# A change to a kernel

A Trainium2 kernel in Tile for eight cores. Each change is traced through the code before it is run; then its result is given, and at the end why.

## The inputs

From the reference program:

~~~python
kernel_name = 'mk_seq_postln_d1_jaxref_r4_8d1ddb'
~~~

The reference program's inputs, by name, type and shape, before any split over the cores:

~~~text
L0_attn_x: bfloat16 [4, 1024, 512]
L0_attn_Wq: bfloat16 [512, 1024]
L0_attn_Wk: bfloat16 [512, 256]
L0_attn_Wv: bfloat16 [512, 256]
L0_attn_Wo: bfloat16 [1024, 512]
L0_attn_lambda_q1: bfloat16 [32]
L0_attn_lambda_k1: bfloat16 [32]
L0_attn_lambda_q2: bfloat16 [32]
L0_attn_lambda_k2: bfloat16 [32]
L0_attn_gn_w: bfloat16 [1024]
L0_attn_gn_b: bfloat16 [1024]
L0_ffn_W_up: bfloat16 [2048, 512]
L0_ffn_W_gate: bfloat16 [2048, 512]
L0_ffn_W_down: bfloat16 [512, 2048]
~~~

## The kernel

This version passes the check below.

~~~python
import math
import ml_dtypes
import numpy as np
import concourse.bass as bass
import concourse.tile as tile
from concourse import mybir
from concourse.replica_groups import PhysicalAddress, get_dma_mask_from_physical, logical_to_physical_core_id
BF = mybir.dt.bfloat16
F32 = mybir.dt.float32
I32 = mybir.dt.int32
ACT = mybir.ActivationFunctionType
ALU = mybir.AluOpType
AX = mybir.AxisListType
ENG = mybir.EngineType
GROUP = [list(range(8))]
T = 1024
SCALE = 1.0 / math.sqrt(32.0)
LIMIT = 70.0
def input_shard_spec():
    j = ("core_b", "hbm")
    r = ("core_a", "core_b", "hbm")
    return {
        "L0_attn_Wq": (None, j),
        "L0_attn_Wk": (None, j),
        "L0_attn_Wv": (None, j),
        "L0_attn_gn_w": (j,),
        "L0_attn_gn_b": (j,),
        "L0_ffn_W_up": (r, None),
        "L0_ffn_W_gate": (r, None),
        "L0_ffn_W_down": (None, r),
    }
def _tables():
    d = np.arange(128) % 32
    inv = 1.0 / 10000.0 ** ((d // 2) * 2 / 32.0)
    ang = inv[:, None] * np.arange(T)[None, :]
    cossin = np.concatenate([np.cos(ang), np.sin(ang)], axis=1)
    rot = np.zeros((128, 128), np.float32)
    for p in range(0, 128, 2):
        rot[p + 1, p] = -1.0
        rot[p, p + 1] = 1.0
    ident = np.eye(128, dtype=np.float32)
    blk = np.kron(np.eye(2), np.ones((64, 64))).astype(np.float32) / 64.0
    heads = np.kron(np.eye(4), np.ones((32, 1)))
    sel = np.zeros((128, 3, 12), np.float32)
    for n in range(3):
        sel[:, n, 4 * n : 4 * n + 4] = heads
    bf = ml_dtypes.bfloat16
    return cossin.astype(bf), np.concatenate([rot, ident, sel.reshape(128, 36)], axis=1).astype(bf), blk
class Slots:
    def tile(self, *a, **k):
        return self.pool.tile(*a, **k)
class Two:
    def __init__(self, pool):
        self.pool, self.order, self.held = pool, ["m0", "m1"], set()
        self.used, self.step = {}, 0
    def free(self):
        for t in self.order:
            if t not in self.held:
                return t, self.used.get(t) == self.step
        return None, True
    def tile(self, shape, dtype, tag=None, name=None, hold=False):
        t, _ = self.free()
        self.order.remove(t)
        self.order.append(t)
        self.used[t] = self.step
        if hold:
            self.held.add(t)
        tile = self.pool.tile(shape, dtype, tag=t, name=name)
        self.last = t
        return tile
    def close(self, t):
        self.held.discard(t)
        self.used[t] = self.step
def kernel(tc, ins, outs):
    nc = tc.nc
    x = ins["L0_attn_x"]
    out = outs[0]
    cossin_np, rotid_np, blk_np = _tables()
    cs_d = nc.inline_tensor(cossin_np, name="cs_tab")
    ri_d = nc.inline_tensor(rotid_np, name="ri_tab")
    bo_d = nc.inline_tensor(blk_np, name="bo_tab")
    with (
        tc.tile_pool(name="const", bufs=1) as cp,
        tc.tile_pool(name="big", bufs=5) as bp,
        tc.tile_pool(name="work", bufs=2) as wp,
        tc.tile_pool(name="psM", bufs=1, space=bass.MemoryType.PSUM) as psM_,
        tc.manual_schedule(engines={ENG.PE, ENG.Activation, ENG.Pool, ENG.DVE}),
    ):
        pid = nc.sync.partition_id()
        psS = Slots()
        psM = Two(psM_)
        xt = [bp.tile([128, 8, 512], BF, tag="big", name=f"x{b}") for b in range(2)]
        xsrc = [x[bass.ds((pid // 4) * 2 + b, 1), :, :].rearrange("o (n p) d -> p (o n) d", p=128) for b in range(2)]
        cs_src = cs_d[:, :].rearrange("p (c t) -> p c t", c=2)
        rotid = cp.tile([128, 292], BF, name="rotid")
        rot = rotid[:, 0:128]
        ident = rotid[:, 128:256]
        sel = rotid[:, 256:292].rearrange("p (n m) -> p n m", n=3)
        wk1 = cp.tile([128, 4, 64], BF, name="wk1")
        wq = cp.tile([128, 4, 256], BF, name="wq")
        wv = cp.tile([128, 4, 64], BF, name="wv")
        cs = cp.tile([128, 2, T], BF, name="cs")
        wnat = bp.tile([128, 4, 1024], BF, tag="big", name="wnat")
        wu_n = wnat[:, 0, :].rearrange("p (n d) -> p n d", n=2)
        wg_n = wnat[:, 1, :].rearrange("p (n d) -> p n d", n=2)
        wd_n = wnat[:, 2, :].rearrange("p (n d) -> p n d", n=4)
        lam4 = cp.tile([128, 4, 32], BF, name="lam4")
        gnwb = cp.tile([128, 2, 2], BF, name="gnwb")
        bones = cp.tile([128, 128], F32, name="bones")
        wo = cp.tile([128, 8, 512], BF, name="wo")
        xres = cp.tile([128, 4, 512], BF, name="xres")
        nc.scalar.dma_start(out=rotid[:], in_=ri_d[:, :])
        nc.scalar.dma_start(out=wk1[:], in_=ins["L0_attn_Wk"][:, :].rearrange("(k p) f -> p k f", p=128))
        nc.scalar.dma_start(out=wq[:], in_=ins["L0_attn_Wq"][:, :].rearrange("(k p) f -> p k f", p=128))
        def load_x(b, n0):
            for n in range(n0, n0 + 4, 2):
                nc.sync.dma_start(out=xt[b][:, n : n + 2, :], in_=xsrc[b][:, n : n + 2, :])
        load_x(0, 0)
        nc.sync.dma_start(out=cs[:, :, 0:512], in_=cs_src[:, :, 0:512])
        nc.sync.dma_start(out=wv[:], in_=ins["L0_attn_Wv"][:, :].rearrange("(k p) f -> p k f", p=128))
        load_x(0, 4)
        nc.sync.dma_start(out=cs[:, :, 512:T], in_=cs_src[:, :, 512:T])
        for n, k in enumerate(("q1", "k1", "q2", "k2")):
            nc.sync.dma_start(out=lam4[:, n, :], in_=ins["L0_attn_lambda_" + k][None, :].to_broadcast([128, 32]))
        nc.sync.dma_start(out=wu_n, in_=ins["L0_ffn_W_up"][:, :].rearrange("(n p) d -> p n d", p=128))
        nc.sync.dma_start(out=wg_n, in_=ins["L0_ffn_W_gate"][:, :].rearrange("(n p) d -> p n d", p=128))
        nc.sync.dma_start(out=wd_n, in_=ins["L0_ffn_W_down"][:, :].rearrange("(n p) e -> p n e", p=128))
        load_x(1, 0)
        load_x(1, 4)
        nc.sync.dma_start(out=gnwb[:, 0, :], in_=ins["L0_attn_gn_w"][:].rearrange("(b p) -> p b", p=128))
        nc.sync.dma_start(out=gnwb[:, 1, :], in_=ins["L0_attn_gn_b"][:].rearrange("(b p) -> p b", p=128))
        nc.sync.dma_start(out=bones[:], in_=bo_d[:, :])
        nc.sync.dma_start(out=wo[:], in_=ins["L0_attn_Wo"][:, :].rearrange("(k p) d -> p k d", p=128))
        nc.sync.dma_start(out=xres[:], in_=x[:, bass.ds(pid * 128, 128), :].rearrange("b p d -> p b d"))
        warm = cp.tile([128, 512], BF, name="warm")
        nc.vector.memset(warm[:], 0.0)
        vaug = [cp.tile([128, 8, 65], BF, name=f"va{b}") for b in range(2)]
        neghalf = cp.tile([128, 2], F32, name="neghalf")
        nc.gpsimd.memset(neghalf[:], -0.5)
        for b in range(2):
            nc.gpsimd.memset(vaug[b][:, :, 64:65], 1.0)
        onesf = cp.tile([128, 128], F32, name="onesf")
        nc.gpsimd.memset(onesf[:], 1.0 / (2048 * 512))
        tri = cp.tile([128, 128], BF, name="tri")
        nc.gpsimd.memset(tri[:], 1.0)
        nc.gpsimd.affine_select(out=tri[:], in_=tri[:], pattern=[[1, 128]], compare_op=ALU.is_ge, fill=0.0, base=0, channel_multiplier=-1)
        ones12 = cp.tile([12, 128], F32, name="ones12")
        nc.gpsimd.memset(ones12[:], 1.0)
        wk = cp.tile([128, 4, 2, 64], BF, name="wk")
        for c in range(2):
            nc.vector.tensor_copy(out=wk[:, :, c, :], in_=wk1[:])
        qk = [cp.tile([128, 3, T], BF, name=f"qr{b}") for b in range(2)]
        OTs = [bp.tile([128, 2, T], BF, tag="OT", bufs=2, name=f"OT{b}") for b in range(2)]
        peak = [cp.tile([12, 2], F32, name=f"peak{b}") for b in range(2)]
        keys = [cp.tile([128, T], BF, name="keys0")[:], cs[:, 0, :]]
        flags = [cp.tile([1, 1], I32, name=f"flag{b}") for b in range(2)]
        class Project:
            def __init__(self, b):
                self.b = b
                self.xT = bp.tile([128, 4, T], BF, tag="big", name=f"xT{b}")
                self.state = {}
            def xpose(self, n, act=False):
                b = self.b
                pt = psM.tile([128, 2, 4, 128], BF, tag="m", name=f"pt{b}_{n}")
                for a in range(2):
                    for k in range(4):
                        nc.tensor.transpose(pt[:, a, k, :], xt[b][:, n + a, k * 128 : (k + 1) * 128], ident)
                dst = self.xT[:, :, n * 128 : (n + 2) * 128].rearrange("p k (a c) -> p a k c", a=2)
                if act:
                    nc.scalar.copy(out=dst, in_=pt[:])
                else:
                    nc.vector.tensor_copy(out=dst, in_=pt[:])
            def proj(self, h, blk, dense=False):
                b = self.b
                if dense:
                    pp = psS.tile([128, 2, 512], F32, tag="S", name=f"pp{b}{h}{blk}")
                    dst, rdst = pp[:, 0, :], pp[:, 1, :]
                else:
                    pp = psM.tile([128, 512], F32, tag="m", name=f"pp{b}{h}{blk}")
                    dst, rdst = pp[:], None
                for k in range(4):
                    w = wk[:, k, :, :] if blk == 2 else wq[:, k, blk * 128 : (blk + 1) * 128]
                    nc.tensor.matmul(dst, lhsT=w, rhs=self.xT[:, k, h * 512 : (h + 1) * 512], start=(k == 0), stop=(k == 3))
                qs = wp.tile([128, 512], BF, tag="qs", bufs=3, name=f"qs{b}{h}{blk}")
                if dense:
                    nc.scalar.copy(out=qs[:], in_=dst)
                else:
                    nc.vector.tensor_copy(out=qs[:], in_=dst)
                t1 = wp.tile([128, 512], BF, tag="t1", name=f"t1{b}{h}{blk}")
                eng = nc.vector if blk == 2 and dense else nc.gpsimd
                eng.tensor_tensor(out=t1[:], in0=qs[:], in1=cs[:, 0, h * 512 : h * 512 + 512], op=ALU.mult)
                sq = self.squares(h)[:, blk, :]
                if dense and blk == 1:
                    nc.scalar.activation(out=sq, in_=qs[:], func=ACT.Square)
                else:
                    nc.vector.tensor_tensor(out=sq, in0=qs[:], in1=qs[:], op=ALU.mult)
                self.state[h, blk] = (qs, t1, rdst)
            def rope(self, h, blk):
                b, qr = self.b, qk[self.b]
                qs, t1, pr = self.state.pop((h, blk))
                if pr is None:
                    prt = psM.tile([128, 512], F32, tag="m", name=f"pr{b}{h}{blk}")
                    pr = prt[:]
                nc.tensor.matmul(pr, lhsT=rot, rhs=qs[:], start=True, stop=True)
                t2 = wp.tile([128, 512], BF, tag="t2", name=f"t2{b}{h}{blk}")
                nc.vector.tensor_tensor(out=t2[:], in0=pr, in1=cs[:, 1, h * 512 : h * 512 + 512], op=ALU.mult)
                nc.vector.tensor_tensor(out=qr[:, blk, h * 512 : (h + 1) * 512], in0=t1[:], in1=t2[:], op=ALU.add)
            def squares(self, h):
                return OTs[1 if self.b else h][:].rearrange("p a (c t) -> p (a c) t", c=2)
            def norms(self, h):
                b = self.b
                pn = psM.tile([12, 512], F32, tag="m", name=f"pn{b}{h}")
                for n in range(3):
                    nc.tensor.matmul(pn[:], lhsT=sel[:, n, :], rhs=self.squares(h)[:, n, :], start=(n == 0), stop=(n == 2))
                nc.vector.tensor_reduce(out=peak[b][:, h : h + 1], in_=pn[:], axis=AX.X, op=ALU.max)
            def suspects(self):
                b = self.b
                self.bad = bad = cp.tile([12, 2], F32, name=f"bad{b}")
                nc.vector.tensor_scalar(out=bad[:], in0=peak[b][:], scalar1=LIMIT / SCALE, scalar2=None, op0=ALU.is_gt)
            def verdict(self):
                b = self.b
                pb = psM.tile([128, 2], F32, tag="m", name=f"pb{b}")
                nc.tensor.matmul(pb[:], lhsT=ones12[:], rhs=self.bad[:], start=True, stop=True)
                tot = cp.tile([128, 1], F32, name=f"tot{b}")
                nc.vector.tensor_reduce(out=tot[:], in_=pb[:], axis=AX.X, op=ALU.add)
                good = cp.tile([128, 1], F32, name=f"good{b}")
                nc.vector.tensor_scalar(out=good[:], in0=tot[:], scalar1=0.5, scalar2=None, op0=ALU.is_lt)
                nc.vector.tensor_scalar(out=keys[b], in0=qk[b][:, 2, :], scalar1=good[:, 0:1], scalar2=None, op0=ALU.mult)
                nc.vector.tensor_copy(out=flags[b][:], in_=tot[0:1, :])
            def vproj(self, h):
                b = self.b
                pv = psM.tile([128, 4, 64], F32, tag="m", name=f"pv{b}{h}")
                for n in range(4):
                    for k in range(4):
                        nc.tensor.matmul(pv[:, n, :], lhsT=self.xT[:, k, (4 * h + n) * 128 : (4 * h + n + 1) * 128], rhs=wv[:, k, :], start=(n == 0 and k == 0), stop=(k == 3), skip_group_check=True)
                nc.vector.tensor_copy(out=vaug[b][:, 4 * h : 4 * h + 4, 0:64], in_=pv[:])
            def dense(self):
                if self.b == 0:
                    self.xpose(0)
                    self.xpose(2, act=True)
                self.proj(0, 2, True)
                self.proj(0, 0, True)
                self.rope(0, 2)
                self.xpose(4)
                if self.b == 1:
                    P0.suspects()
                self.proj(0, 1, True)
                self.rope(0, 0)
                self.xpose(6, act=True)
                if self.b == 1:
                    P0.verdict()
                self.vproj(0)
                self.rope(0, 1)
                self.norms(0)
                if self.b == 1:
                    return
                self.proj(1, 2, True)
                self.proj(1, 0, True)
                self.rope(1, 2)
                P1.xpose(0)
                ternary_abs(0)
                self.proj(1, 1, True)
                self.rope(1, 0)
                P1.xpose(2, act=True)
                ternary_abs(1)
                self.vproj(1)
                self.rope(1, 1)
                self.norms(1)
                ternary_abs(2)
            def half_units(self, h):
                u = [lambda: self.vproj(h)]
                for blk in (2, 0, 1):
                    u += [lambda blk=blk: self.proj(h, blk), lambda blk=blk: self.rope(h, blk)]
                return u
        W = {}
        W["part"] = cp.tile([128, 3], F32, name="wpart")
        def ternary_abs(n):
            nc.scalar.activation(out=wnat[:, 3, :], in_=wnat[:, n, :], func=ACT.Abs, accum_out=W["part"][:, n : n + 1])
        def ternary_gather():
            allp = cp.tile([128, 8, 3], F32, name="allp")
            with tc.collective(replica_groups=GROUP, shared_outs=[allp[:]], sems=1) as cc:
                (s0,) = cc.sems
                inc = cc.remote_dma_broadcast_einops(allp[:], W["part"][:], remote_sem=s0, repeat="R p f -> S p R f")
                cc.wait_inc(s0, inc, acquire=[allp[:]])
            W["allp"] = allp
        def ternary_scale():
            tot = cp.tile([128, 3], F32, name="wtot")
            nc.vector.tensor_reduce(out=tot[:], in_=W["allp"][:].rearrange("p r f -> p f r"), axis=AX.X, op=ALU.add)
            pw = psM.tile([128, 512], F32, tag="m", name="pw")
            nc.tensor.matmul(pw[:, 0:3], lhsT=onesf[:], rhs=tot[:], start=True, stop=True)
            sc = cp.tile([128, 3], F32, name="wsc")
            nc.vector.tensor_scalar(out=sc[:], in0=pw[:, 0:3], scalar1=1e-8, scalar2=None, op0=ALU.add)
            th = cp.tile([128, 2, 3], F32, name="wth")
            nc.vector.tensor_scalar(out=th[:, 0, :], in0=sc[:], scalar1=0.5, scalar2=None, op0=ALU.mult)
            nc.vector.tensor_scalar(out=th[:, 1, :], in0=sc[:], scalar1=-0.5, scalar2=None, op0=ALU.mult)
            ssum = cp.tile([128, 1], F32, name="ssum")
            nc.vector.tensor_tensor(out=ssum[:], in0=sc[:, 1:2], in1=sc[:, 2:3], op=ALU.mult)
            nc.vector.tensor_tensor(out=ssum[:], in0=ssum[:], in1=th[:, 0, 0:1], op=ALU.mult)
            W["th"], W["ssum"] = th, ssum
            W["wsend"] = bp.tile([128, 3072], BF, tag="big", name="wsend")
        def ternary_quant(n, half):
            sl = slice(half * 512, half * 512 + 512)
            w, c, th = wnat[:, n, sl], wnat[:, 3, sl], W["th"]
            nc.vector.tensor_scalar(out=c, in0=w, scalar1=th[:, 0, n : n + 1], scalar2=None, op0=ALU.is_gt)
            nc.vector.tensor_scalar(out=w, in0=w, scalar1=th[:, 1, n : n + 1], scalar2=-1.0, op0=ALU.is_ge, op1=ALU.add)
            nc.gpsimd.tensor_tensor(out=w, in0=w, in1=c, op=ALU.add)
        def ternary_pose(n):
            tq = wnat[:, n, :]
            na, nb = (2, 4) if n < 2 else (4, 2)
            ws = W["wsend"][:, n * 1024 : (n + 1) * 1024].rearrange("p (k a c) -> p a k c", k=nb, a=na)
            pt = psM.tile([128, na, nb, 128], BF, tag="m", name=f"wtp{n}")
            for i in range(na):
                for k in range(nb):
                    s = (i * nb + k) * 128
                    nc.tensor.transpose(pt[:, i, k, :], tq[:, s : s + 128], ident)
            nc.vector.tensor_copy(out=ws, in_=pt[:])
        def ternary_send():
            wall = cp.tile([128, 8, 3072], BF, name="wall")
            with tc.collective(replica_groups=GROUP, shared_outs=[wall[:]], sems=1) as cc:
                (s0,) = cc.sems
                inc = cc.remote_dma_broadcast_einops(wall[:], W["wsend"][:], remote_sem=s0, repeat="R p f -> S p R f")
                cc.wait_inc(s0, inc, acquire=[wall[:]])
            W["wall"] = wall
        bst = [cp.tile([128, 2, 4, 6], F32, name=f"bst{b}") for b in range(2)]
        rls = [cp.tile([128, 16, 4], F32, name=f"rl{b}") for b in range(2)]
        Os = {}
        late, lazy = [], []
        seen = [set(), set()]
        quads = []
        for b in range(2):
            for i in range(7, 3, -1):
                for blk in range(2):
                    for ii in (i, 7 - i):
                        quads += [(b, ii, blk, j) for j in range(ii + 1)]
        quartets = [quads[n : n + 4] for n in range(0, len(quads), 4)]
        NS = len(quads) // 3
        HALF = NS // 2
        LAG = 2
        Stile, etile, accs = {}, {}, {}
        def scores(u, warmup=False):
            S = psS.tile([128, 3, 4, 128], F32, tag="S", name=f"S{u}")
            if warmup:
                nc.tensor.matmul(S[:, 0, :, :].rearrange("p q t -> p (q t)"), lhsT=warm[:, 0:128], rhs=warm[:], start=True, stop=True)
            for q in range(4):
                for s in range(3):
                    k, rg = divmod(3 * u + s, 4)
                    b, i, blk, j = quartets[k][q]
                    qr = qk[b]
                    ps = slice(rg * 32, rg * 32 + 32)
                    nc.tensor.matmul(
                        S[:, s, q, :],
                        lhsT=keys[b][ps, j * 128 : (j + 1) * 128],
                        rhs=qr[ps, blk, i * 128 : (i + 1) * 128],
                        start=True, stop=True, skip_group_check=True,
                    )
            Stile[u] = S
        def exps(u):
            e = wp.tile([128, 3, 4, 128], BF, tag="e", bufs=5, name=f"e{u}")
            nc.scalar.activation(out=e[:].rearrange("p s q t -> p (s q t)"), in_=Stile.pop(u)[:].rearrange("p s q t -> p (s q t)"), func=ACT.Exp, scale=SCALE)
            etile[u] = e
        def mask(u):
            for k in range(3 * u // 4, (3 * u + 2) // 4 + 1):
                s0, s1 = max(4 * k - 3 * u, 0), min(4 * k + 4 - 3 * u, 3)
                for q, (b, i, blk, j) in enumerate(quartets[k]):
                    if j == i:
                        dg = etile[u][:, s0:s1, q, :]
                        nc.vector.tensor_tensor(out=dg, in0=dg, in1=tri[:, None, :].to_broadcast([128, s1 - s0, 128]), op=ALU.mult)
        def av(n, step):
            k, q = divmod(n, 4)
            b, i, blk, j = quartets[k][q]
            if j == 0:
                t, busy = psM.free()
                if t is None or (busy and ready(n) >= step - LAG):
                    return False
                accs[b, i, blk] = psM.tile([128, 4, 65], F32, hold=True, name=f"acc{b}{i}{blk}"), psM.last
            acc, t = accs[b, i, blk]
            for m in range(4):
                u, s = divmod(4 * k + m, 3)
                nc.tensor.matmul(
                    acc[:, m, :], lhsT=etile[u][:, s, q, :], rhs=vaug[b][:, j, :],
                    start=(j == 0 and m == 0), stop=(j == i), skip_group_check=True,
                )
            if j == i:
                psM.close(t)
                finish_block(b, i, blk, acc)
                if blk == 1:
                    late.append((step + 2, b, lambda: transpose_O(b, i)))
            return True
        def ready(n):
            return (4 * (n // 4) + 3) // 3
        def finish_block(b, i, blk, acc):
            if blk == 0:
                Os[b, i] = wp.tile([128, 2, 128], BF, tag="O", bufs=4, name=f"O{b}{i}")
            O = Os[b, i]
            rl = rls[b][:, 2 * i + blk, :]
            ac = wp.tile([128, 4, 65], F32, tag="ac", bufs=4, name=f"ac{b}{i}{blk}")
            nc.vector.tensor_copy(out=ac[:], in_=acc[:])
            nc.vector.reciprocal(out=rl, in_=ac[:, :, 64])
            cf = wp.tile([128, 4], F32, tag="cf", bufs=4, name=f"cf{b}{i}{blk}")
            nc.vector.tensor_tensor(out=cf[:], in0=rl, in1=lamrow[:], op=ALU.mult)
            nrm = wp.tile([128, 2, 2, 64], F32, tag="nrm", bufs=3, name=f"nrm{b}{i}{blk}")
            nc.gpsimd.tensor_tensor(out=nrm[:].rearrange("p a m f -> p (a m) f"), in0=ac[:, :, 0:64], in1=cf[:, :, None].to_broadcast([128, 4, 64]), op=ALU.mult)
            nc.gpsimd.tensor_tensor(out=O[:, blk, :].rearrange("p (a f) -> p a f", a=2), in0=nrm[:, :, 0, :], in1=nrm[:, :, 1, :], op=ALU.add)
        def transpose_O(b, i):
            O, OT = Os.pop((b, i)), OTs[b]
            po = psM.tile([128, 2, 128], BF, tag="m", name=f"po{b}{i}")
            for blk in range(2):
                nc.tensor.transpose(po[:, blk, :], O[:, blk, :], ident)
            nc.vector.tensor_copy(out=OT[:, :, i * 128 : (i + 1) * 128], in_=po[:])
            seen[b].add(i)
            q = i // 2
            if 2 * q in seen[b] and 2 * q + 1 in seen[b]:
                for blk in range(2):
                    lazy.append(lambda blk=blk: nc.vector.bn_stats(out=bst[b][:, blk, q, :], in_=OT[:, blk, q * 256 : (q + 1) * 256]))
        def guard(b):
            flag = flags[b]
            rv = nc.values_load(flag[0:1, 0:1], skip_runtime_bounds_check_because="only compared with zero")
            with tc.If(rv > 0):
                exact_attention(b)
        def exact_attention(b):
            qr, va, OT = qk[b], vaug[b], OTs[b]
            qflat = qr[:].rearrange("p c t -> p (c t)")
            OTflat = OT[:].rearrange("p c t -> p (c t)")
            sx = bp.tile([128, T], F32, tag="big", name=f"xs{b}")
            xe = bp.tile([128, 2, T], BF, tag="big", name=f"xe{b}")
            msk = bp.tile([128, 2 * T], F32, tag="big", name=f"xk{b}")
            mx = wp.tile([128, 1], F32, tag="xm", bufs=1, name=f"xm{b}")
            rl = wp.tile([128, 4], F32, tag="xrl", bufs=1, name=f"xrl{b}")
            nrm = wp.tile([128, 2, 2, 64], F32, tag="nrm", bufs=3, name=f"xn{b}")
            O = wp.tile([128, 128], BF, tag="xO", bufs=1, name=f"xO{b}")
            qsel = wp.tile([128, 128], BF, tag="xq", bufs=1, name=f"xq{b}")
            nc.gpsimd.memset(msk[:], 0.0)
            nc.gpsimd.affine_select(out=msk[:], in_=msk[:], pattern=[[-1, 2 * T]], compare_op=ALU.is_ge, fill=-3.0e38, base=T, channel_multiplier=1)
            with tc.For_i(0, 2) as blk:
                with tc.For_i(0, 8) as i:
                    acc = psM.tile([128, 4, 65], F32, hold=True, name=f"xacc{b}")
                    tacc = psM.last
                    nc.vector.tensor_copy(out=qsel[:], in_=qflat[:, bass.ds(blk * T + i * 128, 128)])
                    for rg in range(4):
                        ps = slice(rg * 32, rg * 32 + 32)
                        for h in range(2):
                            Sx = psM.tile([128, 512], F32, tag="m", name=f"xS{b}{rg}{h}")
                            nc.tensor.matmul(Sx[:], lhsT=qsel[ps, :], rhs=qr[ps, 2, h * 512 : (h + 1) * 512], start=True, stop=True)
                            nc.vector.tensor_tensor(out=sx[:, h * 512 : (h + 1) * 512], in0=Sx[:], in1=msk[:, bass.ds(T - i * 128 + h * 512, 512)], op=ALU.add)
                        nc.vector.tensor_reduce(out=mx[:], in_=sx[:], axis=AX.X, op=ALU.max)
                        nc.vector.tensor_scalar(out=sx[:], in0=sx[:], scalar1=mx[:, 0:1], scalar2=None, op0=ALU.subtract)
                        nc.scalar.activation(out=xe[:, 0, :], in_=sx[:], func=ACT.Exp, scale=SCALE)
                        pt = psM.tile([128, 8, 128], BF, tag="m", name=f"xp{b}{rg}")
                        for j in range(8):
                            nc.tensor.transpose(pt[:, j, :], xe[:, 0, j * 128 : (j + 1) * 128], ident)
                        nc.vector.tensor_copy(out=xe[:, 1, :], in_=pt[:].rearrange("p a b -> p (a b)"))
                        for j in range(8):
                            nc.tensor.matmul(acc[:, rg, :], lhsT=xe[:, 1, j * 128 : (j + 1) * 128], rhs=va[:, j, :], start=(rg == 0 and j == 0), stop=(j == 7), skip_group_check=True)
                    nc.vector.reciprocal(out=rl[:], in_=acc[:, :, 64])
                    nc.vector.tensor_tensor(out=nrm[:].rearrange("p a m f -> p (a m) f"), in0=acc[:, :, 0:64], in1=rl[:, :, None].to_broadcast([128, 4, 64]), op=ALU.mult)
                    nc.vector.scalar_tensor_tensor(
                        out=O[:].rearrange("p (a f) -> p a f", a=2),
                        in0=nrm[:, :, 1, :], scalar=nlam[:, 0:1], in1=nrm[:, :, 0, :], op0=ALU.mult, op1=ALU.add,
                    )
                    psM.close(tacc)
                    po = psM.tile([128, 128], BF, tag="m", name=f"xpo{b}")
                    nc.tensor.transpose(po[:], O[:], ident)
                    nc.vector.tensor_copy(out=OTflat[:, bass.ds(blk * T + i * 128, 128)], in_=po[:])
            for q in range(4):
                for blk in range(2):
                    nc.vector.bn_stats(out=bst[b][:, blk, q, :], in_=OT[:, blk, q * 256 : (q + 1) * 256])
        def group_norm_a(b):
            mv = cp.tile([128, 2, 2], F32, name=f"mv{b}")
            for blk in range(2):
                nc.vector.bn_aggr(out=mv[:, blk, :], in_=bst[b][:, blk, :, :].rearrange("p a b -> p (a b)"))
            sq = cp.tile([128, 2, 1], F32, name=f"sq{b}")
            nc.vector.tensor_tensor(out=sq[:], in0=mv[:, :, 0:1], in1=mv[:, :, 0:1], op=ALU.mult)
            nc.vector.tensor_tensor(out=mv[:, :, 1:2], in0=mv[:, :, 1:2], in1=sq[:], op=ALU.add)
            W["mv", b] = mv
        def group_norm_b(b):
            mv, OT = W["mv", b], OTs[b]
            pg = psM.tile([128, 512], F32, tag="m", name=f"pg{b}")
            nc.tensor.matmul(pg[:, 0:4], lhsT=bones[:], rhs=mv[:].rearrange("p a b -> p (a b)"), start=True, stop=True)
            gs = cp.tile([128, 2, 2], F32, name=f"gs{b}")
            nc.vector.tensor_copy(out=gs[:].rearrange("p a b -> p (a b)"), in_=pg[:, 0:4])
            gv = cp.tile([128, 2], F32, name=f"gv{b}")
            nc.vector.tensor_tensor(out=gv[:], in0=gs[:, :, 0], in1=gs[:, :, 0], op=ALU.mult)
            nc.vector.tensor_tensor(out=gv[:], in0=gs[:, :, 1], in1=gv[:], op=ALU.subtract)
            nc.vector.tensor_scalar(out=gv[:], in0=gv[:], scalar1=1e-5, scalar2=None, op0=ALU.add)
            nc.gpsimd.tensor_tensor(out=gv[:], in0=gv[:], in1=neghalf[:], op=ALU.pow)
            ga = cp.tile([128, 2], F32, name=f"ga{b}")
            nc.vector.tensor_tensor(out=ga[:], in0=gv[:], in1=gn08[:, 0, :], op=ALU.mult)
            gc = cp.tile([128, 2], F32, name=f"gc{b}")
            nc.vector.tensor_tensor(out=gc[:], in0=gs[:, :, 0], in1=ga[:], op=ALU.mult)
            nc.vector.tensor_tensor(out=gc[:], in0=gn08[:, 1, :], in1=gc[:], op=ALU.subtract)
            snd = bp.tile([128, 8, 256], BF, tag="snd", bufs=1, name=f"snd{b}")
            for blk in range(2):
                nc.vector.tensor_scalar(
                    out=snd[:, :, blk * 128 : (blk + 1) * 128],
                    in0=OT[:, blk, :].rearrange("p (r t) -> p r t", r=8),
                    scalar1=ga[:, blk : blk + 1], scalar2=gc[:, blk : blk + 1], op0=ALU.mult, op1=ALU.add,
                )
            W["snd", b] = snd
        def norm_send(b):
            snd = W["snd", b]
            rcv = cp.tile([128, 8, 256], BF, name=f"rcv{b}")
            col = tc.collective(replica_groups=GROUP, shared_outs=[rcv[:]], sems=1)
            cc = col.__enter__()
            (s0,) = cc.sems
            inc = cc.remote_dma_broadcast_einops(rcv[:], snd[:], remote_sem=s0, rearrange="R p S f -> S p R f")
            rcvs[b] = rcv
            def arrive():
                cc.wait_inc(s0, inc, acquire=[rcv[:]])
                col.__exit__(None, None, None)
            return arrive
        rcvs = {}
        def layernorm(u, o, nm):
            st = wp.tile([128, 6], F32, tag="lnst", bufs=3, name=f"lnst{nm}")
            nc.vector.bn_stats(out=st[:], in_=u)
            mv = wp.tile([128, 2], F32, tag="lnmv", bufs=3, name=f"lnmv{nm}")
            nc.vector.bn_aggr(out=mv[:], in_=st[:])
            rs = wp.tile([128, 1], F32, tag="lnrs", bufs=3, name=f"lnrs{nm}")
            nc.vector.tensor_scalar(out=rs[:], in0=mv[:, 1:2], scalar1=1e-5, scalar2=None, op0=ALU.add)
            nc.gpsimd.tensor_tensor(out=rs[:], in0=rs[:], in1=neghalf[:, 0:1], op=ALU.pow)
            return lambda: nc.vector.tensor_scalar(out=o, in0=u, scalar1=mv[:, 0:1], scalar2=rs[:, 0:1], op0=ALU.subtract, op1=ALU.mult)
        class Ffn:
            open, ln = False, None
            def __init__(self, b):
                self.b = b
                self.x1 = cp.tile([128, 2, 512], BF, name=f"x1{b}")
                self.x1T = cp.tile([128, 4, 256], BF, name=f"x1T{b}")
                self.hid = None
                self.y2 = cp.tile([128, 2, 512], BF, name=f"y2{b}")
                self.oall = {}
            def wo(self, g, k0, n):
                b, rcv = self.b, rcvs[self.b]
                if k0 == 0:
                    self.py, self.tpy = psM.tile([128, 512], F32, hold=True, name=f"py{b}{g}"), psM.last
                py, self.open = self.py, k0 + n < 8
                for k in range(k0, k0 + n):
                    s, blk = g * 4 + k // 2, k % 2
                    nc.tensor.matmul(py[:], lhsT=rcv[:, s, blk * 128 : (blk + 1) * 128], rhs=wo[:, k, :], start=(k == 0), stop=(k == 7))
                if not self.open:
                    psM.close(self.tpy)
                    u = wp.tile([128, 512], F32, tag="u", bufs=2, name=f"u{b}{g}")
                    nc.vector.tensor_tensor(out=u[:], in0=py[:], in1=xres[:, 2 * g + b, :], op=ALU.add)
                    self.ln = layernorm(u[:], self.x1[:, g, :], f"a{b}{g}")
            def norm(self):
                ln, self.ln = self.ln, None
                ln()
            def pose(self, g):
                b = self.b
                pool, tag = (psM, "m") if b == 0 else (psS, "S")
                pt = pool.tile([128, 4, 128], BF, tag=tag, name=f"px{b}{g}")
                for k in range(4):
                    nc.tensor.transpose(pt[:, k, :], self.x1[:, g, k * 128 : (k + 1) * 128], ident)
                nc.vector.tensor_copy(out=self.x1T[:, :, g * 128 : (g + 1) * 128], in_=pt[:])
            def expert(self, r):
                b, wall, th_ = self.b, W["wall"], W["th"]
                if self.hid is None:
                    self.hid = bp.tile([128, 16, 256], BF, tag="big", name=f"hid{b}")
                pu = psS.tile([128, 2, 512], F32, tag="S", name=f"pu{b}{r}")
                for w in range(2):
                    for q in range(2):
                        for k in range(4):
                            o = w * 1024 + k * 256 + q * 128
                            nc.tensor.matmul(
                                pu[:, w, q * 256 : (q + 1) * 256], lhsT=wall[:, r, o : o + 128], rhs=self.x1T[:, k, :],
                                start=(k == 0 and q == 0), stop=(k == 3), skip_group_check=True,
                            )
                def evac():
                    th = wp.tile([128, 512], F32, tag="th", name=f"th{b}{r}")
                    nc.scalar.activation(out=th[:], in_=pu[:, 0, :], func=ACT.Tanh, scale=th_[:, 0, 0:1])
                    ug = wp.tile([128, 512], F32, tag="ug", name=f"ug{b}{r}")
                    nc.vector.scalar_tensor_tensor(out=ug[:], in0=th[:], scalar=1.0, in1=pu[:, 0, :], op0=ALU.add, op1=ALU.mult)
                    nc.vector.tensor_tensor(out=self.hid[:, 2 * r : 2 * r + 2, :].rearrange("p a t -> p (a t)"), in0=ug[:], in1=pu[:, 1, :], op=ALU.mult)
                return evac
            def down(self, g):
                b, wall = self.b, W["wall"]
                self.pd = psM.tile([128, 512], F32, tag="m", name=f"pd{b}{g}")
                for k in range(16):
                    nc.tensor.matmul(self.pd[:], lhsT=self.hid[:, k, g * 128 : (g + 1) * 128], rhs=wall[:, k // 2, 2048 + (k % 2) * 512 : 2048 + (k % 2) * 512 + 512], start=(k == 0), stop=(k == 15))
            def rest(self, g):
                b = self.b
                z = wp.tile([128, 512], F32, tag="u", bufs=2, name=f"z{b}{g}")
                nc.vector.scalar_tensor_tensor(out=z[:], in0=self.pd[:], scalar=W["ssum"][:, 0:1], in1=self.x1[:, g, :], op0=ALU.mult, op1=ALU.add)
                return layernorm(z[:], self.y2[:, g, :], f"b{b}{g}")
            def landing(self, g):
                self.oall[g] = bp.tile([128, 8, 512], BF, tag="big", name=f"oall{self.b}{g}")
                nc.gpsimd.memset(self.oall[g][:], 0.0)
            def send_out(self, cc, g):
                oall = self.oall[g]
                for arm in tc.SwitchCoreId([ENG.Pool], n=128):
                    rank = arm.logical % 8
                    first = arm.logical - rank
                    dst = PhysicalAddress.from_phys(logical_to_physical_core_id(first))
                    def mask(r):
                        return get_dma_mask_from_physical(logical_to_physical_core_id(first + r), dst.phys)
                    if rank:
                        cc.remote_dma(oall[:, rank, :], self.y2[:, g, :], remote_sem=cc.sems[2 * g + rank // 4], pid=dst.pnc, routing_id=dst.rid, dma_engine_mask=mask(rank))
                    else:
                        if g == 0:
                            cc.wait_entry_barrier(synchronizes=[oall[:]])
                        for h, (r0, r1) in enumerate(((1, 4), (4, 8))):
                            inc = sum(mask(r).bit_count() for r in range(r0, r1))
                            cc.wait_inc(cc.sems[2 * g + h], inc, acquire=[oall[:, r0:r1, :]])
                rows = out[2 * g + self.b, :, :].rearrange("(r p) d -> p r d", p=128)
                nc.sync.dma_start(out=rows[:, 0, :], in_=self.y2[:, g, :])
                for r0, r1 in ((1, 4), (4, 8)):
                    nc.sync.dma_start(out=rows[:, r0:r1, :], in_=oall[:, r0:r1, :])
            def gather_out(self, g):
                oall = bp.tile([128, 8, 512], BF, tag="big", name=f"oall{self.b}{g}")
                col = tc.collective(replica_groups=GROUP, shared_outs=[oall[:]], sems=1)
                cc = col.__enter__()
                (s0,) = cc.sems
                inc = cc.remote_dma_broadcast_einops(oall[:], self.y2[:, g, :], remote_sem=s0, repeat="R p f -> S p R f")
                def store():
                    cc.wait_inc(s0, inc, acquire=[oall[:]])
                    col.__exit__(None, None, None)
                    nc.sync.dma_start(out=out[2 * g + self.b, :, :].rearrange("(r p) d -> p r d", p=128), in_=oall[:])
                return store
        with tc.tile_pool(name="psA", bufs=3, space=bass.MemoryType.PSUM) as psS.pool:
            pwarm = psS.tile([128, 2, 512], F32, tag="S", name="pwarm")
            for n in range(10):
                nc.tensor.matmul(pwarm[:, n % 2, :], lhsT=warm[:, 0:128], rhs=warm[:], start=True, stop=True)
            P0, P1 = Project(0), Project(1)
            P0.dense()
            P1.dense()
        lprod = cp.tile([128, 2, 32], F32, name="lprod")
        lsum = cp.tile([128, 2], F32, name="lsum")
        lexp = cp.tile([128, 2], F32, name="lexp")
        nlam = cp.tile([128, 1], F32, name="nlam")
        lamrow = cp.tile([128, 4], F32, name="lamrow")
        gn08 = cp.tile([128, 2, 2], F32, name="gn08")
        def lambdas():
            nc.vector.tensor_tensor(out=lprod[:], in0=lam4[:, 0:4:2, :], in1=lam4[:, 1:4:2, :], op=ALU.mult)
            nc.vector.tensor_reduce(out=lsum[:], in_=lprod[:], axis=AX.X, op=ALU.add)
            nc.scalar.activation(out=lexp[:], in_=lsum[:], func=ACT.Exp)
            nc.vector.tensor_tensor(out=nlam[:], in0=lexp[:, 1:2], in1=lexp[:, 0:1], op=ALU.subtract)
            nc.vector.tensor_scalar(out=nlam[:], in0=nlam[:], scalar1=-0.2, scalar2=None, op0=ALU.add)
            nc.vector.memset(lamrow[:], 1.0)
            nc.vector.tensor_copy(out=lamrow[:, 1:4:2], in_=nlam[:].to_broadcast([128, 2]))
        ffn0, ffn1 = Ffn(0), Ffn(1)
        fill, early = [], P1.half_units(1) + [lambda: P1.norms(1), lambda: (P1.suspects(), P1.verdict())]
        tern = [(7, ternary_scale)] + [(12 + 3 * n, lambda n=n: ternary_pose(n)) for n in range(3)]
        arrive = [None, None]
        NQ = len(quads)
        GATE = NQ // 2 + 8
        def pop(u):
            bank, busy = psM.free()
            if ffn0.ln and not ffn0.open:
                ffn0.norm()
            if fill and ffn0.open:
                fill.pop(0)()
            elif not bank:
                return False
            elif early:
                early.pop(0)()
            elif late and late[0][0] <= u - (3 if busy else 0):
                late.pop(0)[2]()
            elif busy:
                return False
            elif tern and tern[0][0] <= u:
                tern.pop(0)[1]()
            elif fill:
                fill.pop(0)()
            else:
                return False
            return True
        with tc.tile_pool(name="psB", bufs=2, space=bass.MemoryType.PSUM) as psS.pool:
            scores(0)
            n = u = 0
            stage, t0, filled = 0, 0, False
            while n < NQ:
                psM.step = u
                if u < NS:
                    exps(u)
                if u + 1 < NS:
                    scores(u + 1, not filled and u >= 2)
                if u == 0:
                    lambdas()
                    ternary_gather()
                filled = pop(u)
                m = 0
                while n < NQ and m < 5 and ready(n) <= u - LAG and not (n == GATE and stage < 2) and av(n, u):
                    n += 1
                    m += 1
                if 9 <= u < 15:
                    ternary_quant((u - 9) // 2, (u - 9) % 2)
                if u >= 20 and not tern and "wall" not in W:
                    ternary_send()
                if u == 21:
                    nc.vector.tensor_scalar(out=gn08[:], in0=gnwb[:], scalar1=0.8, scalar2=None, op0=ALU.mult)
                if stage == 0 and n == GATE and not (late and late[0][1] == 0):
                    while lazy:
                        lazy.pop(0)()
                    guard(0)
                    group_norm_a(0)
                    stage, t0 = 2, u
                elif stage == 2 and psM.free()[0]:
                    group_norm_b(0)
                    stage = 3
                elif stage == 3:
                    arrive[0] = norm_send(0)
                    stage, t0 = 4, u
                elif stage == 4 and u == t0 + 5:
                    arrive[0]()
                    for g in range(2):
                        fill += [lambda g=g, k0=k0: ffn0.wo(g, k0, 3 if k0 < 6 else 2) for k0 in (0, 3, 6)]
                    fill += [lambda: ffn0.pose(0), lambda: ffn0.pose(1)]
                if 1 <= u <= NS:
                    mask(u - 1)
                if lazy:
                    lazy.pop(0)()
                u += 1
            while fill or ffn0.ln:
                if ffn0.ln and not ffn0.open:
                    ffn0.norm()
                if fill:
                    fill.pop(0)()
        with tc.tile_pool(name="psC", bufs=3, space=bass.MemoryType.PSUM) as psS.pool:
            experts = [lambda r=r: ffn0.expert(r) for r in range(8)]
            evacs = []
            def more():
                if experts:
                    evacs.append(experts.pop(0)())
                while evacs:
                    evacs.pop(0)()
            evacs.append(experts.pop(0)())
            while late:
                late.pop(0)[2]()
            more()
            while lazy:
                lazy.pop(0)()
            guard(1)
            evacs.append(experts.pop(0)())
            group_norm_a(1)
            evacs.pop(0)()
            evacs.append(experts.pop(0)())
            group_norm_b(1)
            arrive[1] = norm_send(1)
            more()
            while experts:
                more()
            ffn0.down(0)
            z0 = ffn0.rest(0)
            arrive[1]()
            ffn1.wo(0, 0, 8)
            z0()
            n0, ffn1.ln = ffn1.ln, None
            ffn1.wo(1, 0, 8)
            n0()
            ffn0.down(1)
            ffn1.norm()
            ffn1.pose(0)
            ffn1.pose(1)
            ffn0.rest(1)()
            ffn0.gather_out(0)()
            ffn0.gather_out(1)()
            for r in range(8):
                ffn1.expert(r)()
                if r in (3, 4):
                    ffn1.landing(r - 3)
            with tc.collective(replica_groups=GROUP, shared_outs=[ffn1.oall[g][:] for g in range(2)], sems=4) as cc:
                for g in range(2):
                    ffn1.down(g)
                    ffn1.rest(g)()
                    ffn1.send_out(cc, g)
~~~

## The check

Each version is built for the chip and then run in the instruction-level simulator with its race detector on. The run must end, and the outputs must be finite and agree with the reference within bounds. A version can fail by a data race, a semaphore race, a deadlock, NaN or inf, wrong values, a read of memory that it has not written, or a refusal by the build. The simulator fills memory that was never written with NaN and refuses most reads of bytes that still belong to an earlier tile. Tile gives a tile its slot at its first write; tiles of one tag take their slots in the order in which the code first writes them, while other ready work may be reordered; a deadlock over slots is found when the kernel is built.

## Change 1, to the kernel above

~~~diff
--- before.py
+++ after.py
@@ -181,7 +181,7 @@
                 for k in range(4):
                     w = wk[:, k, :, :] if blk == 2 else wq[:, k, blk * 128 : (blk + 1) * 128]
                     nc.tensor.matmul(dst, lhsT=w, rhs=self.xT[:, k, h * 512 : (h + 1) * 512], start=(k == 0), stop=(k == 3))
-                qs = wp.tile([128, 512], BF, tag="qs", bufs=3, name=f"qs{b}{h}{blk}")
+                qs = wp.tile([128, 512], BF, tag="qs", bufs=4, name=f"qs{b}{h}{blk}")
                 if dense:
                     nc.scalar.copy(out=qs[:], in_=dst)
                 else:
@@ -430,7 +430,7 @@
             O = wp.tile([128, 128], BF, tag="xO", bufs=1, name=f"xO{b}")
             qsel = wp.tile([128, 128], BF, tag="xq", bufs=1, name=f"xq{b}")
             nc.gpsimd.memset(msk[:], 0.0)
-            nc.gpsimd.affine_select(out=msk[:], in_=msk[:], pattern=[[-1, 2 * T]], compare_op=ALU.is_ge, fill=-3.0e38, base=T, channel_multiplier=1)
+            nc.gpsimd.affine_select(out=msk[:], in_=msk[:], pattern=[[-1, 2 * T]], compare_op=ALU.is_ge, fill=-1.0e37, base=T, channel_multiplier=1)
             with tc.For_i(0, 2) as blk:
                 with tc.For_i(0, 8) as i:
                     acc = psM.tile([128, 4, 65], F32, hold=True, name=f"xacc{b}")
~~~

### Trace

1. The diff, in order.
   - Hunk 1, `Project.proj`: tag `qs` in pool `wp` goes from `bufs=3` to `bufs=4`. The tile is [128, 512] BF, 1024 bytes per partition. No PSUM tag, semaphore or shape changes.
   - Hunk 2, `exact_attention`: the `affine_select` on `msk` (F32, [128, 2T], tag `big`) changes its fill from -3.0e38 to -1.0e37. The pattern, base and channel multiplier stay.

2. Hunk 1, space. One more slot adds 1024 bytes per partition. Does SBUF still hold it? The sum by pool, in bytes per partition:
   - `big`, 5 slots of 8192 (xt 8·512·2, xT 4·1024·2, wnat 8192, msk 2048·4 = 8192, hid 16·256·2 = 8192, oall 8192, wsend 6144): 40960. `OT`, 2 × 4096 = 8192. `snd`, 4096. Together 53248.
   - `cp`: rotid 584, wk1 512, wq 2048, wv 512, cs 4096, lam4 256, gnwb 8, bones 512, wo 8192, xres 4096, warm 1024, vaug 2×1040, onesf 512, tri 256, ones12 512, wk 1024, qk 2×6144 = 12288, keys0 2048, wall 49152, rcv 2×4096, x1 2×2048, x1T 2×2048, y2 2×2048, bst 2×192, rl 2×256, allp 96, and small tiles under about 3 KiB even with padding. About 113 KiB.
   - `wp`: qs 4096, t1 2048, t2 2048, e 5×3072 = 15360, O 4×512, ac 4×1040, cf small, nrm 3×1024, u 2×2048, th 2×2048, ug 2×2048, xO 256, xq 256, rest small. About 46 KiB.
   The total is near 52 + 113 + 46 = 211 KiB, against about 208 KiB usable by the Trainium skill's SBUF page. That contradicts a passing base, so the sum needs bytes.

3. Correction by addition. `cp` large items: 584+512+2048+512+4096+256+8+512 = 8528; +8192+4096+1024+2080 = 23920; +512+256+512+1024 = 26224; +12288+2048 = 40560; +49152 = 89712; +8192 = 97904; +4096·3 = 110192; +384+512+96 = 111184. Small tiles (peak, flag, bad, tot, good, neghalf, wpart, wtot, wsc, wth, ssum, lprod 256, lsum, lexp, nlam, lamrow, gn08, mv, sq, gs, gv, ga, gc) are about 36 tiles, near 800 bytes raw, about 1400 padded to 32. `cp` is about 112600.
   `wp`: 4096+2048+2048+15360+2048+4160+128+3072+4096+4096+4096+512 = 45760, plus lnst, lnmv, lnrs, xm and xrl, under 400: about 46150.
   Sum: 53248+112600+46150 = 211998. The limit is about 208 KiB. It fits by about 1 KB, the base by about 2 KB. The margin depends on padding of the small tiles, which the printed lines do not settle exactly; the raw sum is about 211400.

4. Hunk 1, ordering. Could a fourth slot delay a release or create a cycle? `qs` is read by `t1`'s multiply, by the square and by rope's matmul; `rope` pops its state. In `dense`, at most two projections are open before a `rope`. A larger slot count only removes waits on older readers, and Tile draws the remaining dependencies from tile accesses. Each `qs` is written whole by its copy before any reader, so no unwritten byte is met.

5. Hunk 2, legality and range. -1.0e37 is a finite fp32 value, and the select stays on Pool over an SBUF tile. Position kept where T + p - c >= 0 holds 0, otherwise the fill. The read is `msk[:, bass.ds(T - i * 128 + h * 512, 512)]`: for i=0 columns 1024 to 2047, for i=7 128 to 1151, all inside 2048. The masked region is unchanged.

6. Hunk 2, numbers. Does a masked score still vanish? `sx` = S - 1e37 rounds to -1e37, as S is far below its fp32 spacing. The diagonal key is always unmasked, so `mx` is the ordinary row maximum. After subtraction -1e37 times SCALE 0.177 is -1.8e36, and Exp gives 0 at the low saturation. Nothing overflows; the new fill lies farther from the fp32 limit than the old.

7. Is the branch taken? `guard` compares a flag derived from `peak` > LIMIT/SCALE = 396. The drawn inputs are not printed; either way step 6 gives the same attention.

8. Weighing. The mask change preserves every zero. The riskiest item is the added 1024 bytes beside a margin of about 1 KB. The sum in step 3 closes under about 208 KiB, with the fourth `qs` slot already counted. No race, hang or wrong value was followed to a failure. The forecast is a pass, with a build refusal for space as the remaining doubt.

Verdict before the run: it passes the check (chance of passing: 80 in 100).

### Result

The version passed the check.

## Why change 1 passed

A near version produced NaN or inf:

~~~text
concourse.bass_interp.WorkerFailure: Worker process crashed during simulation: 1 (exit code 1), 2 (exit code 1), 3 (exit code 1), 4 (exit code 1), 5 (exit code 1), 6 (exit code 1), 7 (exit code 1), 8 (exit code 1)
Worker 1 raised bass_rust.NonfiniteError: dt.float32@xs0_1679_set:[[1024, 128], [1, 1024]]_scaled_and_biased has 122816 nonfinite elements, 93.701171875%
(The other workers' errors are in this exception's `raised`, and on stderr.)
~~~

From that version to this one:

~~~diff
--- before.py
+++ after.py
@@ -15,5 +15,5 @@
 GROUP = [list(range(8))]
 T = 1024
-SCALE = 64.0 / math.sqrt(32.0)
+SCALE = 1.0 / math.sqrt(32.0)
 LIMIT = 70.0
 def input_shard_spec():
@@ -182,5 +182,5 @@
                     w = wk[:, k, :, :] if blk == 2 else wq[:, k, blk * 128 : (blk + 1) * 128]
                     nc.tensor.matmul(dst, lhsT=w, rhs=self.xT[:, k, h * 512 : (h + 1) * 512], start=(k == 0), stop=(k == 3))
-                qs = wp.tile([128, 512], BF, tag="qs", bufs=3, name=f"qs{b}{h}{blk}")
+                qs = wp.tile([128, 512], BF, tag="qs", bufs=4, name=f"qs{b}{h}{blk}")
                 if dense:
                     nc.scalar.copy(out=qs[:], in_=dst)
@@ -431,5 +431,5 @@
             qsel = wp.tile([128, 128], BF, tag="xq", bufs=1, name=f"xq{b}")
             nc.gpsimd.memset(msk[:], 0.0)
-            nc.gpsimd.affine_select(out=msk[:], in_=msk[:], pattern=[[-1, 2 * T]], compare_op=ALU.is_ge, fill=-3.0e38, base=T, channel_multiplier=1)
+            nc.gpsimd.affine_select(out=msk[:], in_=msk[:], pattern=[[-1, 2 * T]], compare_op=ALU.is_ge, fill=-1.0e37, base=T, channel_multiplier=1)
             with tc.For_i(0, 2) as blk:
                 with tc.For_i(0, 8) as i:
~~~

The easiest place to break is the scaled Exp in `exact_attention`. It evaluates `func=ACT.Exp, scale=SCALE` on `sx`, which at masked keys holds the mask fill minus the row maximum, and the argument SCALE·sx has to stay finite in fp32 (largest finite value about 3.4e38).

Here `SCALE = 1.0 / math.sqrt(32.0)` is 0.1768, so `fill=-1.0e37` becomes about -1.8e36. The old -3.0e38 would become about -5.3e37, also finite. `mx` is an ordinary score because the diagonal key is unmasked, so Exp returns 0 for masked keys.

In the near version SCALE was 64/√32 = 11.31 and the fill -3.0e38. The product is about -3.4e39, beyond fp32. The message names `xs0` as `_scaled_and_biased`, with 122816 nonfinite elements of 131072, 93.7%, and so the scaled input of that Exp. The same SCALE divides `LIMIT / SCALE`, lowering the threshold from about 396 to about 6.2, which likely explains why the guarded branch ran there.

Either of two changed lines removes this overflow: the new `SCALE` with the old fill gives about -5.3e37, and the new fill with the near version's SCALE would give about -1.1e38, still finite (not run). The rule comes from the code's arithmetic and the message; the ScalarE page gives scale applied as an fp32 multiply-add before the lookup.

The fourth `qs` slot adds 1024 bytes and fitted.

On a chip. No chip run of this version is shown, and a pass in the simulator leaves that open.

The trace in hindsight. The forecast was right; step 6 decided it, computing -1.8e36 for the scaled mask.

Step 2 is false: "cp ... About 113 KiB" and "near 52 + 113 + 46 = 211 KiB". Its own listed bytes give about 110 KiB for `cp` and 45 KiB for `wp`, so about 207 KiB; step 3 corrected it.

Step 3's sums of the large items hold. Its "near 800 bytes raw" is false: the small tiles it names add to about 560 bytes, so "the raw sum is about 211400" is too high as well, at about 210800. Only the padding of the small tiles stayed in doubt. The build settles that doubt: it fits.

Step 7 left the branch open; the pass does not show whether it ran.

To carry over. When a mask fill or a softmax scale changes, multiply the most negative fill by the scale the activation applies and check the product against the fp32 limit; check too whether that scale sets a branch threshold.
